# A change to a kernel

A Trainium2 kernel in Tile for eight cores. Each change is traced through the code before it is run; then its result is given, and at the end why.

## The inputs

From the reference program:

~~~python
kernel_name = 'mk_macaron_d1_jaxref_r8_fdc081'
_drawn_inputs = setup_float32
def setup_float32(seed: int=0):
    np.random.seed(seed)
    _w = jnp.asarray
    def _L0_attn_setup():
        import jax, jax.numpy as jnp
        import numpy as np
        EMBED_DIM = 128
        NUM_HEADS = 16
        HEAD_DIM = EMBED_DIM // NUM_HEADS
        MASKED = True
        key = jax.random.key(0)
        ks = jax.random.split(key, 9)
        B, S, E = (4, 256, EMBED_DIM)
        sc = 1.0 / np.sqrt(E)
        return {'x': jax.random.normal(ks[0], (B, S, E), jnp.float32), 'wq': jax.random.normal(ks[1], (E, E), jnp.float32) * sc, 'bq': jax.random.normal(ks[2], (E,), jnp.float32) * 0.02, 'wk': jax.random.normal(ks[3], (E, E), jnp.float32) * sc, 'bk': jax.random.normal(ks[4], (E,), jnp.float32) * 0.02, 'wv': jax.random.normal(ks[5], (E, E), jnp.float32) * sc, 'bv': jax.random.normal(ks[6], (E,), jnp.float32) * 0.02, 'wo': jax.random.normal(ks[7], (E, E), jnp.float32) * sc, 'bo': jax.random.normal(ks[8], (E,), jnp.float32) * 0.02}
    _L0_attn_in = _L0_attn_setup()
    def _L0_ffn_setup():
        import jax, jax.numpy as jnp
        import numpy as np
        N_EXP = 8
        TOP_K = 2
        CAPACITY_FACTOR = 1.25
        key = jax.random.key(0)
        ks = jax.random.split(key, 5)
        B, T, D = (4, 128, 128)
        H = 4 * D
        E = N_EXP
        x = jax.random.normal(ks[0], (B, T, D), jnp.float32)
        gate_w = jax.random.normal(ks[1], (D, E), jnp.float32) * 0.02
        c_fc = jax.random.normal(ks[2], (E, D, H), jnp.float32) * 0.02
        fc_bias = jnp.zeros((E, 1, H), jnp.float32)
        c_proj = jax.random.normal(ks[3], (E, H, D), jnp.float32) * 0.02
        proj_bias = jnp.zeros((E, 1, D), jnp.float32)
        return dict(x=x, gate_w=gate_w, c_fc=c_fc, fc_bias=fc_bias, c_proj=c_proj, proj_bias=proj_bias)
    _L0_ffn_in = _L0_ffn_setup()
    _d = {'L0_attn_x': _L0_attn_in['x'], 'L0_attn_wq': _L0_attn_in['wq'], 'L0_attn_bq': _L0_attn_in['bq'], 'L0_attn_wk': _L0_attn_in['wk'], 'L0_attn_bk': _L0_attn_in['bk'], 'L0_attn_wv': _L0_attn_in['wv'], 'L0_attn_bv': _L0_attn_in['bv'], 'L0_attn_wo': _L0_attn_in['wo'], 'L0_attn_bo': _L0_attn_in['bo'], 'L0_ffn_gate_w': _L0_ffn_in['gate_w'], 'L0_ffn_c_fc': _L0_ffn_in['c_fc'], 'L0_ffn_fc_bias': _L0_ffn_in['fc_bias'], 'L0_ffn_c_proj': _L0_ffn_in['c_proj'], 'L0_ffn_proj_bias': _L0_ffn_in['proj_bias']}
    _x0 = _d['L0_attn_x']
    _d['L0_attn_x'] = jax.random.normal(jax.random.fold_in(jax.random.key(0), 1), (4, 1024, 128), dtype=_x0.dtype)
    del _x0
    return _d
def setup_float32(seed=0):
    import zlib
    import numpy as np
    out = dict(_drawn_inputs(seed))
    spreads = {'L0_ffn_fc_bias': (0.0, 0.452), 'L0_ffn_proj_bias': (0.0, 0.1)}
    factors = {'L0_attn_bq': 8.0, 'L0_attn_bk': 8.0, 'L0_attn_bo': 2.694}
    for name, (base, spread) in spreads.items():
        noise = np.random.default_rng([zlib.crc32(name.encode()), seed]).standard_normal(out[name].shape)
        drawn = base * np.exp(spread * noise) if base else spread * noise
        out[name] = jnp.asarray(drawn.astype(out[name].dtype))
    for name, factor in factors.items():
        out[name] = (out[name] * factor).astype(out[name].dtype)
    return out
def setup_inputs():
    return {k: jnp.asarray(v).astype(jnp.bfloat16) for k, v in setup_float32(0).items()}
~~~

## The kernel

This version passes the check below.

~~~python
import numpy as np
import ml_dtypes
import concourse.bass as bass
import concourse.tile as tile
from concourse import mybir
from concourse.kernels.custom_comms.operand import DstId, remote_transfer
from concourse.kernels.custom_comms.subchip_allgather import plan
from concourse.libnrt import PhysicalAddress, get_dma_mask_from_physical
BF = mybir.dt.bfloat16
F32 = mybir.dt.float32
AF = mybir.ActivationFunctionType
ALU = mybir.AluOpType
AX = mybir.AxisListType
CHIP = [list(range(8))]
CAP = 1280.0
EPS = 1e-5
SCALE = float(1.0 / np.sqrt(8.0))
LIM = 40.0 * 40.0 * 8.0
def input_shard_spec():
    return {"L0_attn_x": (("core_a", "core_b"), None, None)}
def _consts():
    bf = ml_dtypes.bfloat16
    i = np.arange(128)
    c = np.arange(64)
    per = np.zeros((8, 128, 64 + 128 + 8), np.float32)
    big = float(ml_dtypes.finfo(bf).max)
    for r in range(8):
        p, b = r % 2, r // 2
        m = np.zeros((128, 64), np.float32)
        m[:64] = c[:64, None] <= c[None, :]
        m[64:] = c[:64, None] <= c[None, :] - 1 + p
        per[r, :, 0:64] = m * big
        per[r, :, 64:192] = i[:, None] < i[None, :] + p
        per[r, :, 192:200] = (np.arange(8) // 2 < b)[None, :]
    sh = np.zeros((128, 128 * 3 + 4 + 16), np.float32)
    sh[:, 0:128] = np.eye(128)
    sh[:, 128:256] = np.eye(128)
    sh[127, 128:256] -= 1.0
    sh[:, 256:384] = i[:, None] < i[None, :]
    sh[:, 384:388] = i[:, None] // 8 % 4 == np.arange(4)[None, :]
    sh[:, 388:404] = i[:, None] // 8 == np.arange(16)[None, :]
    return per.astype(bf), sh.astype(bf)
def kernel(tc, ins, outs):
    from contextlib import ExitStack
    with ExitStack() as st:
        _kernel(tc, ins, outs[0], st)
def _kernel(tc, ins, out, st):
    from contextlib import ExitStack
    nc = tc.nc
    v, s, t, g = nc.vector, nc.scalar, nc.tensor, nc.gpsimd
    P = 128
    HALF = ((0, 1), (2, 3))
    per_np, sh_np = _consts()
    per_d = nc.inline_tensor(per_np, name="percore")
    sh_d = nc.inline_tensor(sh_np, name="shconst")
    pid = nc.sync.partition_id()
    vpid = v.partition_id()
    cp = st.enter_context(tc.sbuf_pool(name="cp", bufs=1))
    GA = cp.tile([P, 8, 64], BF, name="GA")
    GB = [cp.tile([P, 8, 32], BF, name=f"GB{h}") for h in (0, 1)]
    ko = [cp.tile([P, 2, 256], BF, name=f"ko{h}") for h in (0, 1)]
    every = [cp.tile([P, 2, 8, 128], BF, name=f"every{h}") for h in (0, 1)]
    cc = st.enter_context(
        tc.collective(replica_groups=CHIP, shared_outs=[x[:] for x in (GA, *GB, *ko, *every)], sems=9))
    wk = st.enter_context(tc.sbuf_pool(name="wk", bufs=2))
    ps = st.enter_context(tc.psum_pool(name="ps", bufs=1))
    st.enter_context(tc.manual_schedule())
    turn = {"big": 0, "bank": 0, "esp": 0}
    def big(nm, n=2):
        k = turn["big"] % n
        turn["big"] = k + 1
        return ps.tile([P, 2, 512], F32, name=nm, tag=f"d{k}", offset=4096 * k)
    def single(nm, k, shape=(P, 512), dt=F32):
        return ps.tile(list(shape), dt, name=nm, tag=f"b{k}", offset=2048 * k)
    def bank(nm, k=None):
        if k is None:
            k = 4 + turn["bank"]
            turn["bank"] ^= 1
        return single(nm, k, (P, 2, 2, 128))
    def small(nm, shape=(P, 512), dt=F32, tag="small"):
        return single(nm, {"cx": 6, "small": 7}[tag], shape, dt)
    xf = [cp.tile([P, 2, 2, 128], BF, name=f"xf{h}") for h in (0, 1)]
    def load_x(h):
        nc.sync.dma_start(
            out=xf[h][:], in_=ins["L0_attn_x"][0, 512 * h : 512 * h + 512].rearrange("(j i q) d -> i j q d", j=2, i=128, q=2))
    load_x(0)
    sh = cp.tile([P, 404], BF, name="sh")
    W1r = [cp.tile([P, 2, 512], BF, name=f"w1r{k}") for k in range(4)]
    W1 = cp.tile([P, 8, 512], BF, name="w1")
    W2 = [cp.tile([P, 2, 4, 128], BF, name=f"w2_{k}") for k in range(4)]
    gw = cp.tile([P, 8], BF, name="gw")
    per = cp.tile([P, 200], BF, name="per")
    b2 = cp.tile([P, 128], BF, name="b2")
    bcol = cp.tile([P, 3], BF, name="bcol")
    bo2 = cp.tile([P, 128], BF, name="bo2")
    borow = cp.tile([1, 128], BF, name="borow")
    wraw = cp.tile([P, 4, 128], BF, name="wraw")
    def load_w1(q, k):
        q.dma_start(out=W1r[k][:], in_=ins["L0_ffn_c_fc"][2 * k : 2 * k + 2].rearrange("e d h -> d e h"))
    rb = cp.tile([P, 6, 512], BF, name="rb")
    def load_row(q, k):
        q.dma_start(
            out=rb[:, 2 * k - 2 : 2 * k, :],
            in_=ins["L0_ffn_c_fc"][2 * k : 2 * k + 2, 127:128, :].rearrange("e o h -> o e h").to_broadcast([P, 2, 512]))
    s.dma_start(out=sh[:], in_=sh_d[:, :])
    load_w1(nc.sync, 0)
    s.dma_start(out=W1[127:128, :, :], in_=ins["L0_ffn_fc_bias"][:, :, :].rearrange("e o h -> o e h"))
    load_x(1)
    s.dma_start(out=gw[:], in_=ins["L0_ffn_gate_w"][:, :])
    load_w1(nc.sync, 1)
    load_row(nc.sync, 1)
    load_w1(nc.sync, 2)
    load_row(nc.sync, 2)
    def load_w2(k):
        nc.sync.dma_start(
            out=W2[k][:], in_=ins["L0_ffn_c_proj"][2 * k : 2 * k + 2].rearrange("e (p c) d -> p e c d", c=4))
    load_w2(0)
    load_w1(nc.sync, 3)
    load_row(nc.sync, 3)
    nc.sync.dma_start(out=per[:], in_=per_d[bass.ds(pid, 1), :, :].rearrange("o p f -> (o p) f"))
    load_w2(1)
    ident, drop, tri, hmask = sh[:, 0:128], sh[:, 128:256], sh[:, 256:384], sh[:, 384:388]
    hsum = sh[:, 388:404]
    cmask, ptri, earl = per[:, 0:64], per[:, 64:192], per[:, 192:200]
    warm = cp.tile([P, 2], F32, name="warm")
    g.memset(warm[:], 0.0)
    mhalf = cp.tile([P, 2], F32, name="mhalf")
    g.memset(mhalf[:], -0.5)
    iota8 = cp.tile([P, 8], F32, name="iota8")
    g.iota(iota8[:], pattern=[[1, 8]], base=0, channel_multiplier=0, allow_small_or_imprecise_dtypes=True)
    s.activation(out=warm[:, 1:2], in_=warm[:, 0:1], func=AF.Gelu)
    gwf = cp.tile([P, 8], BF, name="gwf")
    zeros = cp.tile([P, 512], BF, name="zeros")
    v.memset(zeros[:], 0.0)
    def keep_warm(n, bk=7):
        held["idle"] = idle = single("idle", bk)
        for k in range(n):
            t.matmul(idle[:], lhsT=zeros[:, 0:128], rhs=zeros[:], start=True, stop=True)
    held = {}
    keep_warm(7, 5)
    fxT = [cp.tile([P, 256], BF, name=f"fxT{h}") for h in (0, 1)]
    for h in (0, 1):
        v.memset(fxT[h][:], 1.0)
    ones = cp.tile([P, 128], BF, name="ones")
    v.memset(ones[:], 1.0)
    wb = cp.tile([P, 4, 128], BF, name="wb")
    g.memset(wb[:], 0.0)
    g.memset(b2[:], 0.0)
    g.memset(bo2[:], 0.0)
    vA = [cp.tile([P, 4, 16, 9], BF, name=f"vA{h}") for h in (0, 1)]
    esp = [cp.tile([P, 4, 256], BF, name=f"esp{k}") for k in range(4)]
    esq = [cp.tile([P, 8, 128], BF, name=f"esq{k}") for k in (0, 1)]
    for h in (0, 1):
        v.memset(vA[h][:, :, :, 8:9], 1.0)
    for x in esp + esq:
        v.memset(x[:, :, 0:64], 0.0)
    class Norm:
        def __init__(self, src, dst, js, tag):
            self.src, self.dst, self.js, self.tag = src, dst, js, tag
        def stats(self):
            self.sums()
            self.scale()
        def sums(self):
            n = len(self.js)
            self.stt = wk.tile([P, n, 6], F32, name="bst", tag="bst" + self.tag)
            for k, j in enumerate(self.js):
                v.bn_stats(out=self.stt[:, k, :], in_=self.src(j))
        def scale(self):
            n = len(self.js)
            self.mv = wk.tile([P, n, 2], F32, name="mv", tag="mv" + self.tag)
            self.rs = wk.tile([P, n], F32, name="rs", tag="rs" + self.tag)
            for k, j in enumerate(self.js):
                v.bn_aggr(out=self.mv[:, k, :], in_=self.stt[:, k, :])
            ve = wk.tile([P, n], F32, name="ve", tag="ve" + self.tag)
            v.tensor_scalar(out=ve[:], in0=self.mv[:, :, 1], scalar1=EPS, scalar2=None, op0=ALU.add)
            g.tensor_tensor(out=self.rs[:], in0=ve[:], in1=mhalf[:, 0:n], op=ALU.pow)
        def apply(self):
            for k, j in enumerate(self.js):
                v.tensor_scalar(
                    out=self.dst[:, j, :], in0=self.src(j), scalar1=self.mv[:, k, 0:1], scalar2=self.rs[:, k : k + 1],
                    op0=ALU.subtract, op1=ALU.mult,
                )
    def transpose2(src, js, tag="small"):
        pt = small("pt", (P, 256), BF, tag)
        for k, j in enumerate(js):
            t.transpose(pt[:, 128 * k : 128 * (k + 1)], src[:, j, :], ident)
        return pt
    HALF = ((0, 1), (2, 3))
    class Ffn:
        def __init__(self, nm, src, pieces):
            self.nm, self.src, self.pieces = nm, src, pieces
            self.xn = cp.tile([P, 4, 128], BF, name=nm + "xn", tag="ffnxn")
            self.ln = [Norm(src, self.xn, HALF[h], "f") for h in (0, 1)]
            self.oh = [cp.tile([P, len(js), 16], BF, name=f"{nm}oh{k}") for k, (_, _, js) in enumerate(pieces)]
            self.base = [cp.tile([P, 24], BF, name=f"{nm}base{k}") for k in range(len(pieces))]
            self.peer = [cp.tile([P, len(js), 16], BF, name=f"{nm}peer{k}") for k, (_, _, js) in enumerate(pieces)]
            self.ohw = cp.tile([P, 4, 16], F32, name=nm + "ohw", tag="ffnohw")
            self.W = cp.tile([P, 4, 8], F32, name=nm + "W", tag="ffnW")
            self.WT = cp.tile([P, 512], BF, name=nm + "WT", tag="ffnWT")
            self.hT = [[None] * 8, [None] * 8]
            self.lg = {}
            self.op = {}
            self.inited = set()
            self.z = cp.tile([P, 8, 2, 128], BF, name=nm + "z", tag="ffnz")
            self.late = 8
            self.dg = cp.tile([P, 2, 8, 128], BF, name=nm + "dg", tag="ffndg")
        def tr(self, h, tag="small"):
            self.pt = getattr(self, "pt", {})
            self.pt[h] = transpose2(self.xn, HALF[h], tag)
        def evac(self, h):
            v.tensor_copy(out=fxT[h][0:127, :], in_=self.pt[h][0:127, :])
        def gate(self, k, js):
            n = len(self.pieces[k][2])
            if k not in self.lg:
                self.lg[k] = small("lg", (P, n, 8))
            for j in js:
                t.matmul(
                    self.lg[k][:, j - self.pieces[k][2][0], :], lhsT=fxT[j // 2][:, 128 * (j % 2) : 128 * (j % 2) + 128],
                    rhs=gwf[:], start=True, stop=True)
        def route(self, k):
            G, sem, js = self.pieces[k]
            n = len(js)
            ls = wk.tile([P, n, 8], F32, name="ls", tag=f"ls{n}")
            v.tensor_copy(out=ls[:], in_=self.lg[k][:])
            mx = wk.tile([P, n, 8], F32, name="mx", tag=f"mx{n}")
            ix = wk.tile([P, n, 8], mybir.dt.uint32, name="ix", tag=f"ix{n}")
            for a in range(n):
                v.max(out=mx[:, a, :], in_=ls[:, a, :])
            for a in range(n):
                v.max_index(out=ix[:, a, :], in_max=mx[:, a, :], in_values=ls[:, a, :])
            ixf = wk.tile([P, 2 * n], F32, name="ixf", tag=f"ixf{n}")
            v.tensor_copy(out=ixf[:].rearrange("p (a b) -> p a b", b=2), in_=ix[:, :, 0:2])
            ohv = self.oh[k][:].rearrange("p j (k e) -> p (j k) e", k=2)
            v.tensor_tensor(
                out=ohv, in0=iota8[:, None, :].to_broadcast([P, 2 * n, 8]),
                in1=ixf[:, :, None].to_broadcast([P, 2 * n, 8]), op=ALU.is_equal,
            )
            self.inc = cc.remote_dma_broadcast_einops(
                G[:], self.oh[k][:].rearrange("p j f -> p (j f)"), remote_sem=sem, repeat="R p f -> S p R f")
            d = wk.tile([P, n], F32, name="d", tag=f"d{n}")
            v.tensor_tensor(out=d[:], in0=mx[:, :, 0], in1=mx[:, :, 1], op=ALU.subtract)
            self.d = d
        def probs(self, k):
            n = len(self.pieces[k][2])
            j0 = self.pieces[k][2][0]
            th = wk.tile([P, n], F32, name="th", tag=f"th{n}")
            s.activation(out=th[:], in_=self.d[:], func=AF.Tanh, scale=0.5)
            pw = wk.tile([P, n, 2], F32, name="pw", tag=f"pw{n}")
            g.tensor_scalar(out=pw[:, :, 0], in0=th[:], scalar1=0.25, scalar2=0.25, op0=ALU.mult, op1=ALU.add)
            g.tensor_scalar(out=pw[:, :, 1], in0=th[:], scalar1=-0.25, scalar2=0.25, op0=ALU.mult, op1=ALU.add)
            g.tensor_tensor(
                out=self.ohw[:, j0 : j0 + n, :].rearrange("p j (k e) -> p (j k) e", k=2),
                in0=self.oh[k][:].rearrange("p j (k e) -> p (j k) e", k=2),
                in1=pw[:].rearrange("p j k -> p (j k)")[:, :, None].to_broadcast([P, 2 * n, 8]), op=ALU.mult)
        def counts(self, k):
            G, sem, js = self.pieces[k]
            n = len(js)
            cc.wait_inc(sem, self.inc, acquire=[G[:]])
            gs = wk.tile([P, 8, 16], BF, name="gs", tag="gs")
            gm = wk.tile([P, 8, 16], BF, name="gm", tag="gm")
            v.tensor_copy(
                out=self.peer[k][:].rearrange("p j f -> p (j f)"),
                in_=G[:].rearrange("p (b q) f -> p b q f", q=2)[:, bass.ds(vpid // 2, 1), bass.ds(1 - vpid % 2, 1), :].rearrange("p b q f -> p (b q f)"))
            with nc.allow_low_precision("counts up to 32 are exact in bf16"):
                v.tensor_reduce(out=gs[:], in_=G[:].rearrange("p r (j f) -> p r f j", j=n), axis=AX.X, op=ALU.add)
                v.tensor_tensor(out=gm[:], in0=gs[:], in1=earl[:, :, None].to_broadcast([P, 8, 16]), op=ALU.mult)
                v.tensor_reduce(out=self.base[k][:, 16:24], in_=gs[:, :, 0:8].rearrange("p r f -> p f r"), axis=AX.X, op=ALU.add)
                v.tensor_reduce(out=self.base[k][:, 0:16], in_=gm[:].rearrange("p r f -> p f r"), axis=AX.X, op=ALU.add)
        def ranks(self):
            rk = small("rk", (P, 4, 16))
            t.matmul(rk[:, :, :], lhsT=ones[:], rhs=zeros[:, 0:64].rearrange("p (j f) -> p j f", j=4), start=True, stop=False)
            for k, (G, sem, js) in enumerate(self.pieces):
                n, j0 = len(js), js[0]
                for src, tr in ((self.oh[k], tri), (self.peer[k], ptri)):
                    t.matmul(rk[:, j0 : j0 + n, :], lhsT=tr, rhs=src[:], start=False, stop=False)
                    for a, j in enumerate(js):
                        if j < 3:
                            t.matmul(
                                rk[:, j + 1 : 4, :], lhsT=ones[:], rhs=src[:, a : a + 1, :].to_broadcast([P, 3 - j, 16]),
                                start=False, stop=False)
            for k in range(len(self.pieces)):
                t.matmul(rk[:, :, 8:16], lhsT=ones[:], rhs=self.base[k][:, None, 16:24].to_broadcast([P, 4, 8]), start=False, stop=False)
                t.matmul(
                    rk[:, :, :], lhsT=ones[:], rhs=self.base[k][:, None, 0:16].to_broadcast([P, 4, 16]), start=False,
                    stop=k == len(self.pieces) - 1)
            kw = wk.tile([P, 4, 16], F32, name="kw", tag="kw")
            v.scalar_tensor_tensor(out=kw[:], in0=rk[:], scalar=CAP, in1=self.ohw[:], op0=ALU.is_lt, op1=ALU.mult)
            v.tensor_tensor(out=self.W[:], in0=kw[:, :, 0:8], in1=kw[:, :, 8:16], op=ALU.add)
            g.tensor_copy(out=wb[:, :, 0:8], in_=self.W[:])
        def bias(self):
            wt = small("wt", (P, 512), BF, "cx")
            for j in range(4):
                t.transpose(wt[:, 128 * j : 128 * j + 128], wb[:, j, :], ident)
            v.tensor_copy(out=self.WT[:], in_=wt[:])
        def bias_init(self, h, acc):
            self.inited.add(h)
            bp = small("bp", (P, 2, 128), F32, "cx")
            for k, j in enumerate(HALF[h]):
                t.matmul(bp[:, k, :], lhsT=self.WT[:, 128 * j : 128 * j + 128], rhs=b2[:], start=True, stop=True)
            for k, j in enumerate(HALF[h]):
                v.tensor_tensor(out=acc[:, j, :], in0=bp[:, k, :], in1=self.src(j), op=ALU.add)
        def up(self, h, e):
            hp = big("hp")
            hv = hp[:].rearrange("p a b -> p (a b)")
            for c in range(4):
                t.matmul(
                    hv[:, 256 * c : 256 * c + 256], lhsT=W1[:, e, :].rearrange("d (p c) -> d c p", c=4)[:, c, :],
                    rhs=fxT[h][:], start=True, stop=True,
                )
            hT = cp.tile([P, 4, 256], BF, name="hT", tag=f"hT{h}", bufs=8)
            s.activation(out=hT[:].rearrange("p c n -> p (c n)"), in_=hv, func=AF.Gelu)
            self.hT[h][e] = hT
        def down(self, h, e, bk=None):
            if e % 2 == 0 or bk is not None:
                self.bank = bank("op", bk)
            op, hT = self.bank[:, e % 2], self.hT[h][e]
            for k in (0, 1):
                for c in range(4):
                    t.matmul(
                        op[:, k, :], lhsT=hT[:, c, 128 * k : 128 * k + 128], rhs=W2[e // 2][:, e % 2, c, :],
                        start=c == 0, stop=c == 3)
            self.op[h, e] = op
        def add(self, h, e, acc, dst=None):
            op = self.op.pop((h, e))
            for k in (0, 1):
                j = HALF[h][k]
                v.scalar_tensor_tensor(
                    out=(acc if dst is None else dst)[:, j, :], in0=op[:, k, :], scalar=self.W[:, j, e : e + 1],
                    in1=acc[:, j, :], op0=ALU.mult, op1=ALU.add,
                )
        def adds(self, h, e, acc, dst=None):
            self.add(h, e, acc)
            self.add(h, e + 1, acc, dst)
        def downs(self, h, e, k=None):
            self.down(h, e, k)
            self.down(h, e + 1)
        def stash(self, e):
            v.tensor_copy(out=self.z[:, e : e + 2, :, :], in_=self.bank[:])
        def diag(self):
            m = self.late
            for eng, k, e0, n in ((g, 1, m - 4, 4), (v, 0, 0, m), (v, 1, 0, m - 4)):
                if n == 0:
                    continue
                eng.tensor_tensor(
                    out=self.dg[:, k, e0 : e0 + n, :], in0=ident[:, None, :].to_broadcast([P, n, 128]),
                    in1=self.W[:, k, e0 : e0 + n, None].to_broadcast([P, n, 128]), op=ALU.mult)
        def total(self, acc):
            tp = small("tot", (P, 2, 128))
            for k in (0, 1):
                t.matmul(tp[:, k, :], lhsT=self.WT[:, 128 * k : 128 * k + 128], rhs=b2[:], start=True, stop=False)
                for e in range(self.late):
                    t.matmul(
                        tp[:, k, :], lhsT=self.dg[:, k, e, :], rhs=self.z[:, e, k, :], start=False, stop=e == self.late - 1)
            for k in (0, 1):
                v.tensor_tensor(out=acc[:, k, :], in0=tp[:, k, :], in1=self.src(k), op=ALU.add)
    acc1 = cp.tile([P, 4, 128], F32, name="acc1")
    acc2 = cp.tile([P, 4, 128], F32, name="acc2")
    acc3 = cp.tile([P, 4, 128], F32, name="acc3")
    fin = cp.tile([P, 4, 128], BF, name="fin")
    f1 = Ffn("f1", lambda j: xf[j // 2][:, j % 2, bass.ds(vpid % 2, 1), :].rearrange("p q d -> p (q d)"), [(GA, cc.sems[0], (0, 1, 2, 3))])
    wps = {}
    def w1mm(e):
        wps[e] = bank("wp", {0: 4, 1: 2, 2: 4, 3: 3}.get(e))[:].rearrange("p a k d -> p (a k d)")
        t.matmul(wps[e], lhsT=drop, rhs=W1r[e // 2][:, e % 2, :], start=True, stop=True)
    def w1evac(e, eng):
        if eng is s:
            s.activation(out=W1[0:127, e, :], in_=wps[e][0:127, :], func=AF.Copy)
        else:
            v.tensor_copy(out=W1[0:127, e, :], in_=wps[e][0:127, :])
    def w1sub(e):
        v.tensor_tensor(out=W1[0:127, e, :], in0=W1r[e // 2][0:127, e % 2, :], in1=rb[0:127, e - 2, :], op=ALU.subtract)
    f1.late = 4
    v.memset(gwf[:], 0.0)
    f1.ln[0].stats()
    f1.ln[1].sums()
    for e in (0, 1):
        w1mm(e)
        w1evac(e, s)
    gp = small("gp", (P, 8), tag="cx")
    t.matmul(gp[:], lhsT=drop, rhs=gw[:], start=True, stop=True)
    f1.ln[0].apply()
    f1.ln[1].scale()
    f1.tr(0)
    f1.evac(0)
    v.tensor_copy(out=gwf[0:127, :], in_=gp[0:127, :])
    v.tensor_copy(out=warm[:, 0:1], in_=held["idle"][:, 0:1])
    w1sub(2)
    w1sub(3)
    f1.ln[1].apply()
    f1.up(0, 0)
    f1.up(0, 1)
    f1.tr(1, "cx")
    f1.evac(1)
    f1.gate(0, (0, 1, 2, 3))
    w1sub(4)
    f1.route(0)
    v.memset(W2[2][0:1, 0, 0, 0:1], 0.0)
    load_w2(2)
    load_w2(3)
    for k, nm in enumerate(("wq", "wk", "wv", "wo")):
        nc.sync.dma_start(out=wraw[:, k, :], in_=ins["L0_attn_" + nm][:, :])
    nc.sync.dma_start(out=b2[0:8, :], in_=ins["L0_ffn_proj_bias"][:, :, :].rearrange("e o d -> (e o) d"))
    for k, nm in enumerate(("bq", "bk", "bv")):
        nc.sync.dma_start(out=bcol[:, k : k + 1], in_=ins["L0_attn_" + nm][:].rearrange("(p o) -> p o", o=1))
    nc.sync.dma_start(out=borow[:], in_=ins["L0_attn_bo"][:].rearrange("(o d) -> o d", o=1))
    f1.up(0, 2)
    w1sub(5)
    f1.probs(0)
    f1.down(0, 0)
    f1.up(0, 3)
    w1sub(6)
    w1sub(7)
    f1.down(0, 1)
    f1.stash(0)
    f1.up(0, 4)
    f1.down(0, 2)
    f1.up(0, 5)
    f1.counts(0)
    f1.down(0, 3)
    f1.up(0, 6)
    f1.ranks()
    f1.stash(2)
    f1.down(0, 4)
    f1.up(0, 7)
    f1.diag()
    f1.bias()
    f1.down(0, 5)
    f1.up(1, 0)
    f1.total(acc1)
    f1.adds(0, 4, acc1)
    f1.down(0, 6)
    f1.up(1, 1)
    f1.down(0, 7)
    f1.adds(0, 6, acc1)
    f1.up(1, 2)
    hm = cp.tile([P, 4, 64], BF, name="hm")
    g.tensor_copy(out=hm[:], in_=hmask[:, :, None].to_broadcast([P, 4, 64]))
    WT = cp.tile([P, 4, 128], BF, name="WT")
    pw_ = small("pw", (P, 512), BF)
    for k in range(4):
        t.transpose(pw_[:, 128 * k : 128 * k + 128], wraw[:, k, :], ident)
    v.tensor_copy(out=WT[:].rearrange("p k d -> p (k d)"), in_=pw_[:])
    xn2 = cp.tile([P, 4, 128], BF, name="xn2")
    kT = [cp.tile([P, 4, 2, 64], BF, name=f"kT{h}") for h in (0, 1)]
    qs = [cp.tile([P, 256], BF, name=f"qs{h}") for h in (0, 1)]
    qm = [cp.tile([P, 4, 256], BF, name=f"qm{h}") for h in (0, 1)]
    kx = [cp.tile([P, 4, 2, 64], BF, name=f"kx{h}") for h in (0, 1)]
    ln2 = [Norm(lambda j: acc1[:, j, :], xn2, HALF[h], "a") for h in (0, 1)]
    def a_tr(h):
        held["pt"] = transpose2(xn2, HALF[h], ("cx", "small")[h])
    def a_own(h):
        v.tensor_copy(out=ko[h][:, 0, :], in_=held["pt"][:])
        for arm in tc.SwitchCoreId([mybir.EngineType.Pool], n=128):
            me = plan(2, 0)[arm.pa.phys]
            (w,) = [w for w in me.writes if w.dst != me.phys]
            pa = PhysicalAddress.from_phys(w.dst)
            mask = get_dma_mask_from_physical(me.phys, w.dst)
            cc.remote_dma(
                ko[h][:, 1, :], ko[h][:, 0, :], remote_sem=cc.sems[3 + h], pid=pa.pnc, routing_id=pa.rid, dma_engine_mask=mask)
        g.tensor_copy(out=kx[h][:, :, 0, :], in_=ko[h][:, 0, :].rearrange("p (t c) -> p t c", t=4))
    def k_evac(h, q, src, eng):
        dst = kT[h][:, :, q, :]
        src = src.rearrange("p (t c) -> p t c", t=4)
        if eng is s:
            s.activation(out=dst, in_=src, func=AF.Identity, bias=bk32[:])
        else:
            v.tensor_scalar(out=dst, in0=src, scalar1=bcol[:, 1:2], scalar2=None, op0=ALU.add)
    def a_q(h, eng):
        qk = small("qk", (P, 2, 256))
        t.matmul(qk[:, 0, :], lhsT=WT[:, 0, :], rhs=ko[h][:, 0, :], start=True, stop=True)
        t.matmul(qk[:, 1, :], lhsT=WT[:, 1, :], rhs=ko[h][:, 0, :], start=True, stop=True)
        v.tensor_scalar(out=qs[h][:], in0=qk[:, 0, :], scalar1=bcol[:, 0:1], scalar2=None, op0=ALU.add)
        k_evac(h, 0, qk[:, 1, :], eng)
    def a_qm(h):
        for c in (0, 2):
            v.tensor_tensor(
                out=qm[h][:, c : c + 2, :].rearrange("p m (t c) -> p m t c", t=4),
                in0=qs[h][:, None, :].to_broadcast([P, 2, 256]).rearrange("p m (t c) -> p m t c", t=4),
                in1=hm[:, c : c + 2, None, :].to_broadcast([P, 2, 4, 64]), op=ALU.mult)
    def a_peer(h, eng):
        cc.wait_inc(cc.sems[3 + h], 16, acquire=[ko[h][:, 1, :]])
        kp = single("kp", 5, (P, 256))
        t.matmul(kp[:], lhsT=WT[:, 1, :], rhs=ko[h][:, 1, :], start=True, stop=True)
        v.tensor_copy(out=kx[h][:, :, 1, :], in_=ko[h][:, 1, :].rearrange("p (t c) -> p t c", t=4))
        k_evac(h, 1, kp[:], eng)
    def b_q():
        qk = small("qk", (P, 256))
        t.matmul(qk[:], lhsT=WT[:, 0, :], rhs=ko[1][:, 0, :], start=True, stop=True)
        v.tensor_scalar(out=qs[1][:], in0=qk[:], scalar1=bcol[:, 0:1], scalar2=None, op0=ALU.add)
    def b_k():
        cc.wait_inc(cc.sems[4], 16, acquire=[ko[1][:, 1, :]])
        kp = small("kp", (P, 2, 256))
        t.matmul(kp[:].rearrange("p q c -> p (q c)"), lhsT=WT[:, 1, :], rhs=ko[1][:].rearrange("p q c -> p (q c)"), start=True, stop=True)
        v.tensor_copy(out=kx[1][:, :, 1, :], in_=ko[1][:, 1, :].rearrange("p (t c) -> p t c", t=4))
        v.tensor_scalar(
            out=kT[1][:].rearrange("p t q c -> p q t c"), in0=kp[:].rearrange("p q (t c) -> p q t c", t=4),
            scalar1=bcol[:, 1:2], scalar2=None, op0=ALU.add)
    def a_v(h):
        vp = small("vp", (P, 4, 128))
        for b in range(4):
            t.matmul(vp[:, b, :], lhsT=kx[h][:, b, :, :].rearrange("p q c -> p (q c)"), rhs=WT[:, 2, :], start=True, stop=True)
        v.tensor_copy(
            out=vA[h][:, :, :, 0:8].rearrange("p b h d -> p (b h) d"), in_=vp[:].rearrange("p b (h d) -> p (b h) d", h=16))
    def groups(h):
        out = []
        for tb in range(4 * h + 4):
            c0 = max(0, 64 * (tb - 4 * h))
            nx = 2 if c0 < 128 else 4
            out += [(tb, c0, x, nx) for x in range(0, 4, nx)]
        return out
    LAG = 3
    def attend(bg):
        gr = [(h, *x) for h in (0, 1) for x in groups(h)]
        evs = []
        turn["big"] = 0
        last = len(gr) - 1
        due = {p: [p - LAG] for p in range(LAG, last)}
        due[last] = [last - 3, last - 2]
        due[last + 1], due[last + 2] = [last - 1], [last]
        for p in range(len(gr) + 2):
            if p <= last:
                h, tb, c0, x0, nx = gr[p]
                n = 256 - c0
                sps = [big("sp", 3) for _ in (0, 1)]
                for _ in range(3 if p > 13 else 0):
                    t.matmul(sps[0][:, 0, :], lhsT=zeros[:, 0:128], rhs=zeros[:], start=True, stop=True)
                for r in range(4):
                    rows = slice(32 * r, 32 * r + 32)
                    t.matmul(
                        sps[r // 2][:, r % 2, 0 : nx * n].rearrange("p (x c) -> p x c", x=nx),
                        lhsT=kT[tb // 4][rows, tb % 4, :, :].rearrange("p q c -> p (q c)"),
                        rhs=qm[h][rows, x0 : x0 + nx, c0:256], start=True, stop=True)
                for a in (0, 1):
                    if n == 192:
                        ev, pad = esp[turn["esp"] % 4][:], 64
                        turn["esp"] += 1
                    elif n == 64:
                        ev, pad = esq[a][:], 64
                    else:
                        es = wk.tile([P, 1024], BF, name="es", tag="es", bufs=8)
                        ev, pad = es[:].rearrange("p (h c) -> p h c", c=n), 0
                    s.activation(
                        out=ev[:, :, pad : pad + n].rearrange("p (a x) c -> p a x c", a=2),
                        in_=sps[a][:, :, 0 : nx * n].rearrange("p a (x c) -> p a x c", x=nx), func=AF.Exp, scale=SCALE)
                    evs.append((ev, pad))
            for o in due.get(p, ()):
                h, tb, c0, x0, nx = gr[o]
                if tb // 4 == h:
                    for ev, pad in evs[2 * o : 2 * o + 2]:
                        v.tensor_tensor(
                            out=ev[:, :, pad : pad + 64], in0=ev[:, :, pad : pad + 64],
                            in1=cmask[:, None, :].to_broadcast([P, 2 * nx, 64]), op=ALU.min)
            for f in bg.get(p, ()):
                f()
            for o in due.get(p, ()):
                h, tb, c0, x0, nx = gr[o]
                if tb == 0 and x0 == 0:
                    cx = small("cx", (P, 2, 16, 9), tag="cx")
                    held["cx"] = cx
                    t.matmul(cx[:].rearrange("p a h d -> p (a h d)"), lhsT=ones[:], rhs=zeros[:, 0:288], start=True, stop=False)
                for a in (0, 1):
                    ev, pad = evs[2 * o + a]
                    for k in range(2 * nx):
                        hd = 4 * (2 * a + k // nx) + x0 + k % nx
                        for qt in range(c0 // 128, 2):
                            lo = 128 * qt - c0 + pad
                            t.matmul(
                                cx[:, qt, hd, :], lhsT=ev[:, k, lo : lo + 128], rhs=vA[tb // 4][:, tb % 4, hd, :],
                                start=False, stop=False)
                if tb == 4 * h + 3:
                    t.matmul(
                        cx[:].rearrange("p a h d -> p (a h d)"), lhsT=ones[:], rhs=zeros[:, 0:288], start=False, stop=True)
                    p_norm(h)
    def normed(cx, cn):
        cv = cx[:].rearrange("p a h d -> p (a h) d")
        ri = wk.tile([P, 32], F32, name="ri", tag="ri")
        v.reciprocal(out=ri[:], in_=cv[:, :, 8])
        v.tensor_tensor(
            out=cn[:].rearrange("p a (h d) -> p (a h) d", h=16), in0=cv[:, :, 0:8], in1=ri[:, :, None].to_broadcast([P, 32, 8]), op=ALU.mult)
    def p_norm(h):
        held["cn"] = wk.tile([P, 2, 128], BF, name="cn", tag="cn")
        normed(held["cx"], held["cn"])
    n2 = cp.tile([16, 2, 2], F32, name="n2")
    okh = [cp.tile([16, 1], BF, name=f"okh{h}") for h in (0, 1)]
    flag = cp.tile([1, 2], mybir.dt.int32, name="flag")
    unsafe = {}
    sq = [cp.tile([P, 3, 256], BF, name=f"sq{h}") for h in (0, 1)]
    def b_square(h):
        kv = kT[h][:].rearrange("p t q c -> p (t q c)")
        g.tensor_tensor(out=sq[h][:, 0, :], in0=qs[h][:], in1=qs[h][:], op=ALU.mult)
        g.tensor_tensor(out=sq[h][:, 1:3, :].rearrange("p a c -> p (a c)"), in0=kv, in1=kv, op=ALU.mult)
    def b_norms(h):
        for a, n in ((0, 1), (1, 2)):
            pn = small("pn", (16, n * 256))
            t.matmul(pn[:], lhsT=hsum, rhs=sq[h][:, a : a + n, :].rearrange("p a c -> p (a c)"), start=True, stop=True)
            v.tensor_reduce(out=n2[:, h, a : a + 1], in_=pn[:], axis=AX.X, op=ALU.max)
    def b_flag(h):
        kn = n2[:, 0, 1:2]
        if h == 1:
            kn = wk.tile([16, 1], F32, name="kn", tag="kn")[:]
            v.tensor_tensor(out=kn, in0=n2[:, 0, 1:2], in1=n2[:, 1, 1:2], op=ALU.max)
        pr = wk.tile([16, 1], F32, name="pr", tag="pr")
        v.tensor_tensor(out=pr[:], in0=n2[:, h, 0:1], in1=kn, op=ALU.mult)
        v.tensor_scalar(out=okh[h][:], in0=pr[:], scalar1=LIM, scalar2=None, op0=ALU.is_le)
        pf = small("pf", (1, 1))
        t.matmul(pf[:], lhsT=ones[0:16, 0:1], rhs=okh[h][:], start=True, stop=True)
        v.tensor_scalar(out=flag[0:1, h : h + 1], in0=pf[:], scalar1=15.5, scalar2=None, op0=ALU.is_lt)
    def b_load(h):
        unsafe[h] = nc.values_load(flag[0:1, h : h + 1], min_val=0, max_val=1)
    def exact(h, table):
        cn = held["cn"]
        with tc.If(unsafe[h] != 0):
            lm = wk.tile([P, 2, 128], BF, name="lm", tag="lm", bufs=1)
            v.memset(lm[:], 0.0)
            v.memset(lm[:, 1, 0:64], -1e30)
            for b in (0, 1):
                v.tensor_scalar(
                    out=lm[:, b, 64 * b : 64 * b + 64], in0=cmask, scalar1=1.0, scalar2=-1e30, op0=ALU.is_lt, op1=ALU.mult)
            ctx = wk.tile([P, 2, 16, 9], F32, name="fctx", tag="fctx", bufs=1)
            with tc.For_i(0, 16, 1) as hd:
                qh = wk.tile([P, 256], BF, name="fqh", tag="fqh", bufs=1)
                vh = wk.tile([P, 8, 9], BF, name="fvh", tag="fvh", bufs=1)
                cl = wk.tile([P, 1], F32, name="fcl", tag="fcl", bufs=1)
                v.tensor_copy(out=cl[:], in_=hsum[:, bass.ds(hd, 1)])
                v.tensor_scalar(out=qh[:], in0=qs[h][:], scalar1=cl[:], scalar2=None, op0=ALU.mult)
                for k in range(h + 1):
                    v.tensor_copy(
                        out=vh[:, 4 * k : 4 * k + 4, :], in_=vA[k][:, :, bass.ds(hd, 1), :].rearrange("p b o d -> p b (o d)"))
                for qt in (0, 1):
                    nb = 4 * h + 2 * qt + 2
                    sv = big("fsp", 1)[:].rearrange("p a b -> p (a b)")
                    for kb in range(0, nb, 4):
                        m = min(4, nb - kb)
                        t.matmul(
                            sv[:, 128 * kb : 128 * (kb + m)], lhsT=qh[:, 128 * qt : 128 * qt + 128],
                            rhs=kT[kb // 4][:, 0:m, :, :].rearrange("p t q c -> p (t q c)"), start=True, stop=kb + 4 < nb)
                    for b in (0, 1):
                        kb = nb - 2 + b
                        t.matmul(sv[:, 128 * kb : 128 * kb + 128], lhsT=lm[:, b, :], rhs=ident, start=False, stop=b == 1)
                    mx = wk.tile([P, 2], F32, name="fmx", tag="fmx")
                    v.tensor_reduce(out=mx[:, 0:1], in_=sv[:, 0 : 128 * nb], axis=AX.X, op=ALU.max)
                    v.tensor_scalar(out=mx[:, 1:2], in0=mx[:, 0:1], scalar1=-SCALE, scalar2=None, op0=ALU.mult)
                    pe = wk.tile([P, 1024], BF, name="fpe", tag="fpe", bufs=1)
                    s.activation(out=pe[:, 0 : 128 * nb], in_=sv[:, 0 : 128 * nb], func=AF.Exp, scale=SCALE, bias=mx[:, 1:2])
                    pt = single("fpt", 4, (P, 1024), BF)
                    for kb in range(nb):
                        t.transpose(pt[:, 128 * kb : 128 * kb + 128], pe[:, 128 * kb : 128 * kb + 128], ident)
                    pT = wk.tile([P, 1024], BF, name="fpT", tag="fpT", bufs=1)
                    v.tensor_copy(out=pT[:, 0 : 128 * nb], in_=pt[:, 0 : 128 * nb])
                    cx = small("fcx", (P, 9))
                    for kb in range(nb):
                        t.matmul(cx[:], lhsT=pT[:, 128 * kb : 128 * kb + 128], rhs=vh[:, kb, :], start=kb == 0, stop=kb == nb - 1)
                    v.tensor_copy(out=ctx[:, qt, bass.ds(hd, 1), :].rearrange("p o d -> p (o d)"), in_=cx[:])
            normed(ctx, cn)
            if table is not None:
                s.activation(out=warm[:, 1:2], in_=warm[:, 0:1], func=table)
    def p_tr(h):
        pt = transpose2(held["cn"], (0, 1))
        cT = wk.tile([P, 256], BF, name="cT", tag="cT")
        v.tensor_copy(out=cT[:], in_=pt[:])
        held["cT"] = cT
    def p_out(h):
        xp = small("xp", (P, 2, 128))
        for k in (0, 1):
            t.matmul(xp[:, k, :], lhsT=held["cT"][:, 128 * k : 128 * k + 128], rhs=WT[:, 3, :], start=True, stop=False)
            t.matmul(xp[:, k, :], lhsT=ones[:], rhs=bo2[:], start=False, stop=True)
        v.tensor_tensor(out=acc2[:, 2 * h : 2 * h + 2, :], in0=xp[:], in1=acc1[:, 2 * h : 2 * h + 2, :], op=ALU.add)
    bk32 = cp.tile([P, 1], F32, name="bk32")
    g.tensor_copy(out=bk32[:], in_=bcol[:, 1:2])
    ln2[0].stats()
    f1.up(1, 3)
    f1.bias_init(1, acc1)
    f1.up(1, 4)
    ln2[0].apply()
    f1.up(1, 5)
    f1.up(1, 6)
    a_tr(0)
    a_own(0)
    f1.up(1, 7)
    a_q(0, s)
    a_qm(0)
    f1.downs(1, 0, 4)
    a_peer(0, v)
    s.activation(out=warm[:, 1:2], in_=warm[:, 0:1], func=AF.Exp)
    f1.adds(1, 0, acc1)
    f2 = Ffn("f2", lambda j: acc2[:, j, :], [(GB[h], cc.sems[1 + h], HALF[h]) for h in (0, 1)])
    def obias():
        pb = small("pbo", (P, 128))
        t.matmul(pb[0:1, :], lhsT=bcol[:, 2:3], rhs=WT[:, 3, :], start=True, stop=True)
        v.tensor_tensor(out=bo2[0:1, :], in0=pb[0:1, :], in1=borow[:], op=ALU.add)
    attend({
        0: [lambda: f1.downs(1, 2, 6), lambda: a_v(0)],
        1: [lambda: f1.downs(1, 4, 7), lambda: f1.adds(1, 2, acc1), lambda: f1.downs(1, 6, 6), lambda: f1.adds(1, 4, acc1),
            lambda: f1.adds(1, 6, acc1), lambda: ln2[1].stats()],
        4: [lambda: ln2[1].apply(), lambda: a_tr(1), lambda: a_own(1), b_q, lambda: a_qm(1)],
        5: [lambda: b_square(0), lambda: b_norms(0)],
        6: [lambda: b_flag(0)],
        7: [lambda: b_load(0)],
        8: [b_k],
        9: [lambda: a_v(1), lambda: b_square(1)],
        10: [lambda: exact(0, None), lambda: p_tr(0), obias],
        11: [lambda: p_out(0), lambda: f2.ln[0].stats()],
        12: [lambda: f2.ln[0].apply()],
        13: [lambda: f2.tr(0), lambda: f2.evac(0)],
        14: [lambda: f2.gate(0, HALF[0]), lambda: f2.route(0)],
        15: [lambda: f2.probs(0)],
        16: [lambda: b_norms(1), lambda: b_flag(1)],
        17: [lambda: b_load(1)],
        18: [lambda: f2.counts(0)],
        20: [lambda: turn.update(big=1), lambda: f2.up(0, 0)],
    })
    f2.up(0, 1)
    exact(1, AF.Gelu)
    p_tr(1)
    f2.up(0, 2)
    p_out(1)
    f2.ln[1].stats()
    f2.down(0, 0)
    f2.up(0, 3)
    f2.down(0, 1)
    f2.stash(0)
    f2.up(0, 4)
    f2.down(0, 2)
    f2.up(0, 5)
    f2.ln[1].apply()
    f2.tr(1)
    f2.evac(1)
    f2.down(0, 3)
    f2.gate(1, HALF[1])
    f2.route(1)
    f2.stash(2)
    f2.up(0, 6)
    f2.probs(1)
    f2.down(0, 4)
    f2.up(0, 7)
    f2.down(0, 5)
    f2.counts(1)
    f2.stash(4)
    f2.up(1, 0)
    f2.down(0, 6)
    f2.up(1, 1)
    f2.down(0, 7)
    f2.up(1, 2)
    f2.stash(6)
    f2.ranks()
    f2.down(1, 0)
    f2.up(1, 3)
    f2.diag()
    f2.bias()
    f2.down(1, 1)
    f2.up(1, 4)
    f2.down(1, 2)
    f2.bias_init(1, acc3)
    f2.adds(1, 0, acc3)
    f2.up(1, 5)
    f2.total(fin)
    f2.down(1, 3)
    ov = out.rearrange("b (j i q) d -> j i b (q d)", j=4, i=128, q=2)
    def store(h):
        inc = []
        for k, j in enumerate(HALF[h]):
            inc.append(cc.remote_dma_broadcast_einops(
                every[h][:, k, :, :], fin[:, j, :], remote_sem=cc.sems[5 + j], repeat="R p d -> S p R d"))
        for k, j in enumerate(HALF[h]):
            cc.wait_inc(cc.sems[5 + j], inc[k], acquire=[every[h][:, k, :, :]])
            nc.sync.dma_start(out=ov[j], in_=every[h][:, k, :, :].rearrange("p (b q) d -> p b (q d)", q=2))
    store(0)
    f2.adds(1, 2, acc3)
    f2.up(1, 6)
    f2.down(1, 4, 4)
    f2.add(1, 4, acc3)
    f2.up(1, 7)
    for e in (5, 6, 7):
        f2.down(1, e, e)
        f2.add(1, e, acc3, fin if e == 7 else None)
    store(1)
~~~

## The check

Each version is built for the chip and then run in the instruction-level simulator with its race detector on. The run must end, and the outputs must be finite and agree with the reference within bounds. A version can fail by a data race, a semaphore race, a deadlock, NaN or inf, wrong values, a read of memory that it has not written, or a refusal by the build. The simulator fills memory that was never written with NaN and refuses most reads of bytes that still belong to an earlier tile. Tile gives a tile its slot at its first write; tiles of one tag take their slots in the order in which the code first writes them, while other ready work may be reordered; a deadlock over slots is found when the kernel is built. The race detector takes semaphore waits and drains, with what follows from them, as order. Queue order serves between TensorE's matmuls and transposes, except in the row-tile case below; on another engine it does not order a compute instruction's write after an earlier compute instruction's read, whatever the distance. It also counts as data races, when nothing orders them, two engines on one PSUM bank and 32-partition quadrant, reads included; two matmuls from different row tiles of one tiling mode into one bank and quadrant; and two Pool instructions in which different Q7 cores both read or both write the same 16 partitions, the cores being counted from each operand's start partition. A wait on an engine's compute instruction covers its earlier compute instructions. Most reads of SBUF or PSUM bytes last written under another tensor's name are refused, padding included.

## Change 1, to the kernel above

~~~diff
--- before.py
+++ after.py
@@ -585,23 +585,24 @@
     flag = cp.tile([1, 2], mybir.dt.int32, name="flag")
     unsafe = {}
     sq = [cp.tile([P, 3, 256], BF, name=f"sq{h}") for h in (0, 1)]
-    def b_square(h):
+    def b_sqq(h):
+        g.tensor_tensor(out=sq[h][:, 0, :], in0=qs[h][:], in1=qs[h][:], op=ALU.mult)
+    def b_sqk(h):
         kv = kT[h][:].rearrange("p t q c -> p (t q c)")
-        g.tensor_tensor(out=sq[h][:, 0, :], in0=qs[h][:], in1=qs[h][:], op=ALU.mult)
         g.tensor_tensor(out=sq[h][:, 1:3, :].rearrange("p a c -> p (a c)"), in0=kv, in1=kv, op=ALU.mult)
-    def b_norms(h):
-        for a, n in ((0, 1), (1, 2)):
-            pn = small("pn", (16, n * 256))
-            t.matmul(pn[:], lhsT=hsum, rhs=sq[h][:, a : a + n, :].rearrange("p a c -> p (a c)"), start=True, stop=True)
-            v.tensor_reduce(out=n2[:, h, a : a + 1], in_=pn[:], axis=AX.X, op=ALU.max)
-    def b_flag(h):
+    def b_norm(h, a):
+        pn = small("pn", (16, 512 if a else 256))
+        t.matmul(pn[:], lhsT=hsum, rhs=sq[h][:, a : 2 * a + 1, :].rearrange("p a c -> p (a c)"), start=True, stop=True)
+        v.tensor_reduce(out=n2[:, h, a : a + 1], in_=pn[:], axis=AX.X, op=ALU.max)
+    def b_ok(h):
         kn = n2[:, 0, 1:2]
         if h == 1:
             kn = wk.tile([16, 1], F32, name="kn", tag="kn")[:]
-            v.tensor_tensor(out=kn, in0=n2[:, 0, 1:2], in1=n2[:, 1, 1:2], op=ALU.max)
+            g.tensor_tensor(out=kn, in0=n2[:, 0, 1:2], in1=n2[:, 1, 1:2], op=ALU.max)
         pr = wk.tile([16, 1], F32, name="pr", tag="pr")
-        v.tensor_tensor(out=pr[:], in0=n2[:, h, 0:1], in1=kn, op=ALU.mult)
-        v.tensor_scalar(out=okh[h][:], in0=pr[:], scalar1=LIM, scalar2=None, op0=ALU.is_le)
+        g.tensor_tensor(out=pr[:], in0=n2[:, h, 0:1], in1=kn, op=ALU.mult)
+        g.tensor_scalar(out=okh[h][:], in0=pr[:], scalar1=LIM, scalar2=None, op0=ALU.is_le)
+    def b_flag(h):
         pf = small("pf", (1, 1))
         t.matmul(pf[:], lhsT=ones[0:16, 0:1], rhs=okh[h][:], start=True, stop=True)
         v.tensor_scalar(out=flag[0:1, h : h + 1], in0=pf[:], scalar1=15.5, scalar2=None, op0=ALU.is_lt)
@@ -692,21 +693,22 @@
         0: [lambda: f1.downs(1, 2, 6), lambda: a_v(0)],
         1: [lambda: f1.downs(1, 4, 7), lambda: f1.adds(1, 2, acc1), lambda: f1.downs(1, 6, 6), lambda: f1.adds(1, 4, acc1),
             lambda: f1.adds(1, 6, acc1), lambda: ln2[1].stats()],
+        3: [lambda: b_sqq(0), lambda: b_sqk(0)],
         4: [lambda: ln2[1].apply(), lambda: a_tr(1), lambda: a_own(1), b_q, lambda: a_qm(1)],
-        5: [lambda: b_square(0), lambda: b_norms(0)],
-        6: [lambda: b_flag(0)],
-        7: [lambda: b_load(0)],
-        8: [b_k],
-        9: [lambda: a_v(1), lambda: b_square(1)],
+        5: [lambda: b_norm(0, 0), lambda: b_sqq(1)],
+        6: [lambda: b_norm(0, 1)],
+        7: [lambda: b_ok(0)],
+        8: [b_k, lambda: b_sqk(1)],
+        9: [lambda: a_v(1), lambda: b_flag(0), lambda: b_load(0)],
         10: [lambda: exact(0, None), lambda: p_tr(0), obias],
         11: [lambda: p_out(0), lambda: f2.ln[0].stats()],
         12: [lambda: f2.ln[0].apply()],
         13: [lambda: f2.tr(0), lambda: f2.evac(0)],
         14: [lambda: f2.gate(0, HALF[0]), lambda: f2.route(0)],
-        15: [lambda: f2.probs(0)],
-        16: [lambda: b_norms(1), lambda: b_flag(1)],
-        17: [lambda: b_load(1)],
-        18: [lambda: f2.counts(0)],
+        15: [lambda: f2.probs(0), lambda: b_norm(1, 0)],
+        16: [lambda: b_norm(1, 1), lambda: b_ok(1)],
+        18: [lambda: f2.counts(0), lambda: b_flag(1)],
+        19: [lambda: b_load(1)],
         20: [lambda: turn.update(big=1), lambda: f2.up(0, 0)],
     })
     f2.up(0, 1)
~~~

### Trace

1. The hunks in order.
 - `b_square` splits into `b_sqq` (Pool, `sq[h][:, 0, :]`) and `b_sqk` (Pool, `sq[h][:, 1:3, :]`).
 - `b_norms` becomes `b_norm(h, a)`: one `pn` in bank 7 (tag `b7`), one reduce into `n2[:, h, a]`.
 - `b_flag` loses its head to `b_ok`. The ops on `kn`, `pr` and `okh[h]` move from Vector to Pool, with shapes [16, 1]. `b_flag` keeps `pf` (bank 7) and `flag`.
 - The `attend` table: squares of half 0 at 3. Norms of half 0 at 5 and 6, ok at 7, flag and load at 9. `b_sqq(1)` at 5, `b_sqk(1)` at 8. Norms of half 1 at 15 and 16, ok at 16, flag at 18, load at 19. Key 17 disappears.

2. Does every key run, and in time? `groups(0)` gives tb 0..3 with c0 = 0, 64, 128, 192 and nx = 2, 2, 4, 4, so 2+2+1+1 = 6 entries. `groups(1)` gives 8 for tb 0..3, then 2+2+1+1, so 14. The total is 20, `last` = 19, and p runs 0..21. Keys 3, 18, 19 and 20 all lie inside, and no key is repeated. `unsafe[0]` is set at 9 and used by `exact(0, None)` at 10. `unsafe[1]` is set at 19 and used by `exact(1, AF.Gelu)` after `attend`. Both names exist before use.

3. Slices of `b_norm`: `a : 2 * a + 1` is 0:1 for a=0 and 1:3 for a=1. The rhs widths are 256 and 512, and `512 if a else 256` gives `pn` as (16, 256) and (16, 512) in fp32. The larger is 2048 bytes, one bank. The results go to `n2[:, h, 0:1]` and `n2[:, h, 1:2]`, the same places as in the old loop. Closed.

4. Are the squares taken from written data? `qs[0]` and `kT[0][:, :, 0, :]` are written in `a_q(0, s)`, and `kT[0][:, :, 1, :]` in `a_peer(0, v)`. Both precede `attend`, so key 3 reads complete tiles. `qs[1]` is written by `b_q` at 4, and `b_sqq(1)` is at 5. `kT[1]` is written whole by `b_k` at 8, and `b_sqk(1)` follows in the same list. Nothing later rewrites `qs` or `kT`. Each half has its own `sq` tile, so no square overwrites one that TensorE still reads. Closed by `8: [b_k, lambda: b_sqk(1)]`.

5. `n2` is filled a column at a time: (0,0) at 5, (0,1) at 6, (1,0) at 15, (1,1) at 16. `b_ok(0)` at 7 reads `n2[:, 0, 0:1]` and `kn = n2[:, 0, 1:2]`, both written. `b_ok(1)` reads (0,1), (1,1) and (1,0), and the last of them is written just before it in key 16. Vector's writes at 15 and 16 use other bytes than Pool's reads at 7, so no write meets an earlier read of the same column. No NaN fill is reached.

6. Legality of the new Pool operands: `n2`, `kn`, `pr` and `okh` are all SBUF tiles. PSUM is closed to Pool, as the Trainium skill's PSUM page states, and the PSUM readers stay on Vector: `v.tensor_reduce(... in_=pn[:] ...)` and `v.tensor_scalar(out=flag...in0=pf[:]...)`. `max`, `mult` and `is_le` are elementwise; Pool already runs `tensor_tensor` with `pow` and `mult`, and `tensor_scalar` with two immediates. The skill does not list Pool's ALU operations, so `is_le` there carries a small residue. The output 0 or 1 is exact in bf16, and no reduction is written in bf16, so a low-precision refusal has no object.

7. Pool to Pool: `kn` feeds `pr`, and `pr` feeds `okh`. The Trainium skill's GPSIMD page warns that consecutive Pool instructions are no barrier between Q7 cores. Is another core involved? Every operand starts at partition 0 and covers 16 partitions, so core 0 owns them in each instruction. These are also tracked tile accesses, so a true dependence gets its wait. The squares likewise start at partition 0 on 128 partitions, core k on 16k..16k+15 in both. No mismatched core pair arises.

8. Slots of the new ops: `pr` is allocated twice in all, in a pool with `bufs=2`; `kn` once. No slot is reused, so neither a WAR nor a slot wait exists. `okh[0]` and `okh[1]` are separate.

9. Bank 7, tag `b7`, is one slot: each tile must be read out before the next one's first write in code order.
 - Key 4: `pt` of `a_tr(1)` is read by `a_own(1)`, then `qk` in `b_q` is read by Vector.
 - Keys 5 and 6: `pn` is written and reduced within each call.
 - Key 8: `kp` is read within `b_k`.
 - Key 9: `vp` is copied out, then `pf` is written and read.
 - Key 10: `pt` of `p_tr(0)`, then `pbo`.
 - Key 14: `lg` is fully copied by `route(0)`, so `pn` at 15 finds it free.
 - Key 16: `pn`; key 18: `pf`, read by the flag op in the same call.
 No tile is held across a later allocation, so no slot cycle forms. Each next matmul waits for Vector's read, so bank 7 has no two engines at once.

10. Row tiles: the `pf` matmul contracts 16 partitions, while the score matmuls take row tiles 0, 32, 64, 96. The latter write `sps`, from `big("sp", 3)`, in banks 0 to 5. `pf` is in bank 7, so the PSUM page's hazard of different row tiles in one bank does not reach it. The neighbour `vp` is K=128 and is read out before `pf`. Closed.

11. Can the later flag hang? At 18, `f2.counts(0)` waits for peers' broadcasts, then `b_flag(1)` puts its Vector op behind it, and `b_load(1)` at 19 waits for `flag`. Each core's own send is created by `f2.route(0)` at 14, before that wait. Its needs are the gate and the routing ops, none of which depends on `b_flag(1)` or the load. Pool's `b_ok(1)` at 16 waits for Vector's norm reduces, which precede `counts`. All waits point backwards in code order, across cores too. For half 0, `b_ok(0)` at 7 waits on Vector at 6, and the flag follows at 9. No cycle.

12. Does the core switch matter? `a_own(1)` at 4 branches on Pool between the squares at 3 and the norm at 5. The squares are complete tracked writes into `sq[0]`, and the reader comes afterwards under the same name. `hm` and `bk32` are Pool writes consumed past the first switch in the same way, but what settles it is that Tile tracks the RAW edge from `sq[0]` to the matmul. Semaphores and `cc` increments are unchanged in number.

13. Values: max, product, comparison and count keep operands and constants (`LIM`, 15.5), so the flags carry the same meaning. `exact` receives unchanged inputs.

14. No fault is met. The riskiest new access is Pool's read of `n2` in `b_ok(1)`, closed by `16: [lambda: b_norm(1, 1), lambda: b_ok(1)]` with the tracked dependence on Vector's reduce. The small residue is a refusal of `is_le` on Pool. The forecast is a pass.

Verdict before the run: it passes the check (chance of passing: 90 in 100).

### Result

The version was refused by the build.

~~~text
AssertionError: tensor_tensor on nc.gpsimd: max with in0 dt.float32, in1 dt.float32 and out dt.float32 has no Pool-engine datapath: with a floating-point out the Pool engine runs only pow, or add, subtract and mult on floating-point inputs (neuron-cc: NCC_IBIR766 "the Pool engine only supports pow/add/subtract/mult for float TensorTensor", or NCC_IXCG966 / NCC_IXCG083 when in0 is a 32- or 64-bit integer); use nc.vector.tensor_tensor
~~~

## Trying a fix

The message refuses `max` in a `tensor_tensor` on `nc.gpsimd` with float32 inputs and output: there Pool runs only pow, add, subtract and mult. The only such line is `g.tensor_tensor(out=kn, ... op=ALU.max)` in `b_ok`, under `if h == 1`; `n2` and `kn` are both F32. The change moved it from Vector to Pool. `b_ok(0)` at key 7 skips the branch, so `b_ok(1)` at key 16 brings the refusal. This repair supplies the larger of the two key norms on Vector: this line returns there, as the message advises. The `pr` product is mult, which is allowed. `is_le` is a `tensor_scalar`, outside this rule, and `b_ok(0)` had already built it. The other Pool `tensor_tensor` calls use mult or pow.

~~~diff
--- before.py
+++ after.py
@@ -599,5 +599,5 @@
         if h == 1:
             kn = wk.tile([16, 1], F32, name="kn", tag="kn")[:]
-            g.tensor_tensor(out=kn, in0=n2[:, 0, 1:2], in1=n2[:, 1, 1:2], op=ALU.max)
+            v.tensor_tensor(out=kn, in0=n2[:, 0, 1:2], in1=n2[:, 1, 1:2], op=ALU.max)
         pr = wk.tile([16, 1], F32, name="pr", tag="pr")
         g.tensor_tensor(out=pr[:], in0=n2[:, h, 0:1], in1=kn, op=ALU.mult)
~~~

Float max now runs on Vector, as in the passing kernel, after the reduces it reads. Pool's product now has its tracked wait on `kn` from Vector instead of from Pool; all waits still point backwards, and no tile or byte of space is added. The remaining risk is a later refusal of Pool's `is_le` with its BF output, or a fault the build stop hid. Since `b_ok(0)` was traced before the refusal, a pass is likely. Chance of passing: 88 in 100.

The patched version passed the check.

The run confirms that `max` was the refused operation and that `pr` and `is_le` build and run correctly on Pool; the patched version was not run on a chip. The patch cures the fault. It gives up one line of the move, half 1's maximum, which stays on Vector behind the reduces. Pool's product now needs `kn` from Vector, a dependence that the change had kept within Pool.

## Why change 1 failed

The rule that decides the case comes from the build's message: an operation has to exist for the engine and the dtypes, and a float-output `tensor_tensor` on Pool has only the four that it lists. In the passing kernel the same maximum stood on `v.tensor_tensor`, and that choice of engine protected it.

On a chip. The build refuses this version, so no program exists and nothing reaches a chip.

The trace in hindsight. Step 6 went wrong. It wrote "`max`, `mult` and `is_le` are elementwise; Pool already runs `tensor_tensor` with `pow` and `mult`" and let those two stand for `max`. Every Pool `tensor_tensor` in the passing code uses `pow` or `mult`, never `max`, and all printed float maxima are on Vector, which showed that this use was new. That pattern alone does not prove a refusal; the operation list is in the message.

The step also put its doubt on `is_le`, and step 14 repeated it as the only residue. The patched version, with `is_le` still on Pool through `g.tensor_scalar`, passed, so the doubt fell on the wrong line. Step 14's "No fault is met" rests on step 6 and is false too. Its choice of `b_ok(1)` as riskiest was near the fault, but for the ordering of the read of `n2`, not for the operation.

To carry over. When a change moves a `tensor_tensor` from Vector to Pool, check its operation together with its dtypes: by the build's message, a float output on Pool allows only pow, add, subtract and mult. A different operation already running on that engine is no evidence.
